# A change to a kernel

A Trainium2 kernel in raw Bass. Each change is traced through the code before it is run; then its result is given, and at the end why.

## The inputs

From the reference program:

~~~python
kernel_name = 'mk_conv_seq_d2_conv_nchw64_r2_2a6a9c'
~~~

The reference program's inputs, by name, type and shape:

~~~text
x: float32 [8, 32, 128, 128]
L0_conv_conv_w: float32 [72, 32]
L0_conv_bn_gamma: float32 [72]
L0_conv_bn_beta: float32 [72]
L0_conv_bn_mean: float32 [72]
L0_conv_bn_var: float32 [72]
L0_conv_lamb_l: float32 [32]
L0_conv_lamb_h: float32 [32]
L0_conv_inside_all: float32 [32, 1, 1]
L1_conv_w1: float32 [32, 32, 20, 20]
~~~

## The kernel

This version passes the check below. Parts that the changes do not touch are left out, as marked.

~~~python
from contextlib import ExitStack
import numpy as np
import concourse.bass as bass
from concourse import mybir
N, C, H = 8, 32, 128
MODES = 20
GROUPS, TAPS = 8, 9
J, Q, S = 4, 3, 2
SQ = S * Q
IDX = SQ + 2
FN = 32
YC = 2 * FN
KT = TAPS + 1
KROWS = GROUPS * TAPS + 2
KPAD = 80
PLANE = SQ * MODES
NB1 = MODES + 1
WIDE = SQ * NB1
ND, NA, NB = 2 * WIDE, 3 * SQ * 8, 4 * WIDE
NTAB = ND + NA + NB
NTERM = 9
NROW = NB
TROWS = 32 + KT
HALF = 33
NW = 2 * HALF
NF = MODES + 1
TRIPLES = 12
BPAD = 32
REACH = 4
LOWER = 12
EARLY = 2
SUMMED = 5
FRONT = EARLY + 1
LATE = N - EARLY + 2
O_LT = 0
O_RU = 2 * YC
O_BAS = O_RU + 4 * FN
O_BT = O_BAS + 384
O_TW = O_BT + N * N
O_LH = O_TW + NW
O_TURN = O_LH + 3 * H
NC128 = O_TURN + S * Q * C + 14
P_A, P_B = 0, C
P_ONE = 2 * C
P_GAMMA, P_BETA, P_MEAN, P_VAR = (P_ONE + 1 + i for i in range(4))
P_PICK = P_VAR + 1
NPAR = P_PICK + 64
# ... lines 48 to 50 left out
def column(s, b):
    return b if s == 0 else (MODES - b) % MODES
# ... lines 53 to 55 left out
def channel_order():
    return np.arange(C).reshape(2, C // 4, 2).transpose(0, 2, 1).reshape(-1)
def blur_matrix(n):
    k = gaussian()
    m = np.zeros((n, n))
    for o in range(n):
        for i in range(2 * REACH + 1):
            m[o, min(max(o + i - REACH, 0), n - 1)] += k[i]
    return m
def constants():
    th = 2 * np.pi / H
# ... lines 67 to 122 left out
    taps = np.concatenate([d.reshape(KT, J, ND), f.reshape(KT, J, NA), e.reshape(KT, J, NB)], 2)
# ... lines 124 to 128 left out
    rows = blur_matrix(H)
    tw = (tw.reshape(128, H) @ rows.T)[:, kept] * (0.5 / (H * H))
    tw[:, HALF] = 0
    lh = np.zeros((3, 128, H))
    for s in range(3):
        for a in range(MODES + 1):
            lh[s, s * NF + a] = rows @ np.cos(th * h * a)
            lh[s, 64 + s * NF + a] = rows @ np.sin(th * h * a)
    wide = np.zeros((128, NC128), np.float32)
    order = np.arange(C).reshape(C // 2, 2).T.reshape(-1)
    lt = lt.reshape(H // 2, 2, YC).reshape(H // 2, -1)
    wide[:, O_LT:O_RU] = np.concatenate([lt, lt])
    wide[:, O_RU:O_BAS] = ru.reshape(H, -1)
    wide[:, O_BAS:O_BAS + 3 * WIDE] = basis.reshape(1, -1)
    wide[:, O_BT:O_TW] = blur_matrix(N).T.reshape(1, -1)
    wide[:, O_TW:O_LH] = tw
    wide[:, O_LH:O_TURN] = lh.reshape(3, 128, H // 2, 2).transpose(1, 0, 3, 2).reshape(128, -1)
    for s in range(S):
        for q in range(Q):
            at = O_TURN + (s * Q + (q if s == 0 else Q - 1 - q)) * C
# ... lines 149 to 152 left out
def hartley_conv_kernel(nc, x, wide, taps_table, params, conv_wt, mix_w, out):
    fp32 = mybir.dt.float32
    ALU = mybir.AluOpType
    ACT = mybir.ActivationFunctionType
    AX = mybir.AxisListType
    UNITS = 2
    HC = C // 2
    G1 = 8
    NG1 = C // G1
    def view(ap, *dims):
        return bass.AP(tensor=ap.tensor, offset=ap.offset, ap=[ap.ap[0], *[list(d) for d in dims]])
    def from_(n, least):
        return not isinstance(n, int) or n >= least
    ctx = ExitStack()
    with ctx:
        def sb(name, shape):
            return ctx.enter_context(nc.sbuf_tensor(name, shape, fp32))
        def sem(name):
            return ctx.enter_context(nc.semaphore(name))
        x_ring = sb("x_ring", [128, 2, C // 2, 2, H])
        k_wide = sb("k_wide", [128, NC128])
# ... lines 174 to 187 left out
        parts = sb("parts", [128, 2, 2, Q * MODES])
# ... lines 189 to 191 left out
        mixin_a = sb("mixin_a", [128, Q * MODES, J, 3, FRONT])
        mixin_b = sb("mixin_b", [128, Q * MODES, J, 3, LATE])
        mixed = sb("mixed", [Q * C, FRONT + LATE, S * J, BPAD])
        modes = sb("modes", [128, 2, (C + 2) * NF + 1])
        cols = sb("cols", [128, 2, TRIPLES, NW])
        rows = sb("rows", [128, 2, C // 2, 2, H])
        ps = ctx.enter_context(nc.psum_tensor("ps", [128, 8, 512], fp32))
        consts_in, params_in, table_in, rest_in = map(
# ... lines 200 to 206 left out
        coef_done, coef_used, f_step, parts_done, spread_done, acc_done, last_share = map(
            sem, ("coef_done", "coef_used", "f_step", "parts_done", "spread_done", "acc_done", "last_share"))
        zeroed, mixin_dve, mixin_act, mixin_pool, mix_done, mixed_act, mixed_dve, fixed = map(
            sem, ("zeroed", "mixin_dve", "mixin_act", "mixin_pool", "mix_done", "mixed_act", "mixed_dve", "fixed"))
        gaps_zero, turned, modes_act, modes_dve, t_done, cols_act, cols_dve = map(
            sem, ("gaps_zero", "turned", "modes_act", "modes_dve", "t_done", "cols_act", "cols_dve"))
        f_done, rows_act, rows_dve = map(sem, ("f_done", "rows_act", "rows_dve"))
        out_done = [sem(f"out_done{i}") for i in range(2)]
        B_DATA, B_LF, B_COEF = 4, 5, 6
        B_T, B_F = 3, (5, 6, 7)
        B_IDLE = 3
        B_TURN, B_MIX_A, B_MIX_B = 1, 0, (0, 7, 0)
        F_LINKS = 7
        WPART = S * Q * MODES // 8
        def const(offset, *dims):
            return view(k_wide[:, offset:offset + 1], *dims)
        block = ctx.enter_context(nc.Block())
        CHUNKS = [(s, r, 6 if s == 0 else 5) for s in range(3) for r in range(2)]
        PLACED = (1, 1, 2, 2, 3, 3)
        ROUND = 3
        SHARE = blur_matrix(N)
        def row_bank(n, k):
            return B_F[k % 2] if n < EARLY else B_F[k % 3]
        def row_bank_before(n, k):
            for back in range(n * 6 + k - 1, -1, -1):
                if row_bank(back // 6, back % 6) == row_bank(n, k):
                    return back // 6, back % 6
        def modes_kept_act(n):
            return 2 * (n + 1) if n < EARLY else EARLY + n + 1
        def modes_kept_dve(n):
            return max(n + 1 - EARLY, 0)
        def cols_kept_act(n):
            return n + 2
        def cols_kept_dve(n):
            return n
        def mixed_slot(n):
            return n if n < EARLY else n + 1
        def raw_slot(m):
            return EARLY if m == SUMMED else FRONT + LATE - N + m
        def shares(n):
            return [m for m in range(SUMMED, N) if SHARE[n, m]]
        def fixes(n):
            return sum(len(shares(k)) for k in range(n + 1))
        @block.sync
        def _(sp):
# ... lines 252 to 271 left out
            for g in range(NG1):
                load(1, g)
            sp.dma_start(k_wide[:, O_BAS:O_TW], wide[:, O_BAS:O_TW]).then_inc(basis_in, 16)
            for n in range(2, N):
                for g in range(NG1):
# ... lines 277 to 279 left out
                if n == 5:
                    sp.dma_start(k_wide[:, O_TW:], wide[:, O_TW:]).then_inc(rest_in, 16)
            by_pair = out.rearrange("n (k g) h w -> n k (g h w)", g=2).rearrange("n k (q e) -> n q k e", e=2 * H)
            for n in range(N):
                for s in range(3):
                    sp.wait_ge(rows_act, n * ROUND + PLACED[2 * s])
                    sp.wait_ge(rows_dve, n * ROUND + PLACED[2 * s])
                    sp.dma_start(by_pair[n, :, s:HC:3, :],
                                 rows[:, n % 2, s:HC:3, :, :].rearrange("q k r w -> q k (r w)")
                                 ).then_inc(out_done[n % 2], 16)
            for u in range(2):
                sp.wait_ge(out_done[u], 48 * (N // 2))
        @block.tensor
        def _(pe):
            def keep_busy(count, bank=0):
                for _ in range(count):
                    nc.tensor.matmul(ps[:, bank, 0:256], idle[:, 0:128], idle[:, :], start=True, stop=True)
# ... lines 297 to 325 left out
            def filter_logits(n):
                if n == 0:
                    pe.wait_ge(params_in, 32)
                else:
                    pe.wait_ge(kb_done, n)
                pe.wait_ge(data_out, n + 1)
                nc.tensor.matmul(ps[0:GROUPS * TAPS, B_LF, 0:1], conv_sb[:, :], data[0:C, n % 2, 0, 0, 0:1],
                                 start=True, stop=True).then_inc(lf_done, 1)
# ... lines 334 to 337 left out
            def coefficients(n):
                if n == 0:
                    pe.wait_ge(table_in, 32)
                else:
                    pe.wait_ge(coef_used, n)
                pe.wait_ge(kb_done, n + 1)
                for j in range(J):
                    for part, size in ((0, ND + NA), (1, NB)):
                        rows_in = slice(32 * part, 32 * part + KT)
                        last = nc.tensor.matmul(ps[32 * j:32 * j + 32, B_COEF + part, 0:size],
                                                kb[rows_in, n % 2, :], table[rows_in, j * NROW:j * NROW + size],
                                                start=True, stop=True)
                last.then_inc(coef_done, 1)
# ... lines 351 to 355 left out
            for n in range(1, N):
# ... lines 357 to 364 left out
                pick_taps(n - 1)
            def mix(mixin, count, place, bs):
                for b in bs:
                    bank, at = place(b)
                    for q in range(Q):
                        for s in range(S):
                            last = nc.tensor.matmul(
                                view(ps[q * C:(q + 1) * C, bank, at:at + 1], (1, 2 * J * count)),
                                w_sb[:, (s * Q + q) * MODES + b, :],
                                mixin[:, q * MODES + b, :, 1 - s:3 - s, :], start=(s == 0), stop=(s == 1))
                return last
            def mix_early(bs):
                return mix(mixin_a, FRONT, lambda b: (B_MIX_A, b * 2 * J * FRONT), bs)
            def mix_late(part):
                pe.wait_ge(mixin_act, 2)
                pe.wait_ge(mixin_pool, 2)
                pe.wait_ge(mixin_dve, 1)
                if part == 2:
                    pe.wait_ge(mixed_act, 2)
                mix(mixin_b, LATE, lambda b: (B_MIX_B[part], b % 8 * 2 * J * LATE),
                    range(part * 8, min(part * 8 + 8, MODES))).then_inc(mix_done, 1)
            coefficients(N - 2)
            stage2(N - 1)
            pe.wait_ge(weights_in, 8 * 16)
            pe.wait_ge(mixin_act, 1)
            pe.wait_ge(mixin_pool, 1)
            mix_early(range(8))
            filter_logits(N - 1)
            mix_early(range(8, MODES)).then_inc(mix_done, 1)
            pick_taps(N - 1)
            keep_busy(1, B_IDLE)
            coefficients(N - 1)
            pe.wait_ge(rest_in, 16)
            def turn(n):
                pe.wait_ge(mixed_act, 1)
                if n:
                    pe.wait_ge(fixed, fixes(n))
                if n == 0:
                    pe.wait_ge(gaps_zero, 1)
                else:
                    pe.wait_ge(modes_act, modes_kept_act(n - 1))
                    pe.wait_ge(modes_dve, modes_kept_dve(n - 1))
                for s in range(S):
                    for j in range(J):
                        here = [q for q in range(Q) if (Q * j + q <= MODES // 2 if s == 0
                                                        else 0 < Q * j + q < MODES // 2)]
                        a = Q * j + here[0] if s == 0 else MODES - (Q * j + here[-1])
                        first = here[0] if s == 0 else Q - 1 - here[-1]
                        size = len(here) * C
                        for quad in range(4):
                            to = a + quad % 2
                            bank, slot = (0, to) if to < LOWER else (1, to - LOWER)
                            last = nc.tensor.matmul(
                                ps[32 * quad:32 * quad + 32, B_TURN + bank, slot * C:slot * C + size],
                                mixed[:, mixed_slot(n), s * J + j, :],
                                k_wide[0:Q * C, O_TURN + (s * Q + first) * C:O_TURN + (s * Q + first) * C + size],
                                start=True, stop=True)
                last.then_inc(turned, 1)
            def to_columns(n):
                u = n % 2
                pe.wait_ge(modes_act, modes_kept_act(n))
                pe.wait_ge(modes_dve, modes_kept_dve(n))
                if n:
                    pe.wait_ge(cols_act, cols_kept_act(n - 1))
                    pe.wait_ge(cols_dve, cols_kept_dve(n - 1))
                for t in range(TRIPLES):
                    first = t // 6 * HC + t % 6 * 3
                    for half in (slice(0, 64), slice(64, 128)):
                        last = nc.tensor.matmul(ps[half, B_T + t // 6, (t % 6) * NW:(t % 6 + 1) * NW],
                                                modes[half, u, first * NF:first * NF + 64],
                                                k_wide[half, O_TW:O_TW + NW], start=True, stop=True)
                    if t in (5, TRIPLES - 1):
                        last.then_inc(t_done, 1)
            def to_rows(n, part):
                u = n % 2
                if part == 0:
                    pe.wait_ge(cols_act, cols_kept_act(n))
                    pe.wait_ge(cols_dve, cols_kept_dve(n))
                for k in range(3 * part, 3 * part + 3):
                    s, r, nt = CHUNKS[k]
                    before = row_bank_before(n, k)
                    if before:
                        pe.wait_ge(rows_act if before[1] % 2 == 0 else rows_dve, before[0] * ROUND + PLACED[before[1]])
                    for g in range(2):
                        last = nc.tensor.matmul(ps[64 * g:64 * g + 64, row_bank(n, k), 0:nt * NW],
                                                const(O_LH + s * H + r * H // 2, (1, H // 2)),
                                                cols[:, u, 6 * g:6 * g + nt, :], start=True, stop=True)
                    last.then_inc(f_done, 1)
            turn(0)
            keep_busy(2, B_IDLE)
            to_columns(0)
            turn(1)
            pe.wait_ge(coef_used, N)
            to_rows(0, 0)
            to_columns(1)
            to_rows(0, 1)
            for part in range(3):
                mix_late(part)
            to_rows(1, 0)
            turn(2)
            to_rows(1, 1)
            to_columns(2)
            turn(3)
            for n in range(EARLY, N):
# ... lines 469 to 471 left out
                if n + 2 < N:
                    turn(n + 2)
                to_rows(n, 1)
        def place_modes(copy, bank, u):
            lo, size = (0, LOWER) if bank == 0 else (LOWER, NF - LOWER)
            return copy(view(modes[:, u, lo:lo + 1], (NF, C), (1, size)),
                        view(ps[:, B_TURN + bank, 0:1], (1, C), (C, size)))
        def place_rows(copy, n, k):
            s, r, nt = CHUNKS[k]
            return copy(view(rows[:, n % 2, s, r, 0:1], (3 * 2 * H, nt), (H - HALF, 2), (1, HALF)),
                        view(ps[:, row_bank(n, k), 0:1], (NW, nt), (HALF, 2), (1, HALF)))
        def unmix(copy, bank, b0, nb, first, count):
            row, step = S * J * BPAD, 2 * J * count
            copy(view(mixed[:, first, 0, b0:b0 + 1], (BPAD, J), (row, count), (1, nb)),
                 view(ps[0:Q * C, bank, 0:1], (2 * count, J), (1, count), (step, nb)))
            skip = 0
            if b0 == 0:
                skip = 1
                copy(view(mixed[:, first, J, 0:1], (BPAD, J), (row, count)),
                     view(ps[0:Q * C, bank, count:count + 1], (2 * count, J), (1, count)))
            top, at = MODES - b0 - skip, count + skip * step
            return copy(view(mixed[:, first, J, top:top + 1], (BPAD, J), (row, count), (-1, nb - skip)),
                        view(ps[0:Q * C, bank, at:at + 1], (2 * count, J), (1, count), (step, nb - skip)))
        def place_parts(copy, mixin, j, n0, count, source, step):
            part = slice(C * j, C * j + C)
            size = mixin.shape[-1]
            return copy(view(mixin[part, 0, j, 0, n0:n0 + 1], (size, 2), (J * 3 * size, Q * MODES), (1, count)),
                        view(source[part], (Q * MODES, 2), (1, Q * MODES), (step, count)))
        def place_minus(negate, mixin, j, n0, count, source, step):
            part = slice(C * j, C * j + C)
            size = mixin.shape[-1]
            return negate(view(mixin[part, 0, j, 2, n0:n0 + 1], (J * 3 * size, Q * MODES), (1, count)),
                          view(source[part], (1, Q * MODES), (step, count)))
        @block.scalar
        def _(act):
# ... lines 507 to 521 left out
            nc.scalar.activation(bn[:, 1:2], bn[:, 0:1], ACT.Sqrt).then_inc(root_done, 1)
            def negate(out, in_):
                return nc.scalar.mul(out, in_, -1.0)
            for n in range(N - 1):
                taps(n)
            act.wait_ge(acc_done, SUMMED)
            act.wait_ge(zeroed, 1)
            for j in range(J):
                place_minus(negate, mixin_a, j, 0, EARLY, acc[:, 0, 0:1], PLANE)
            act.wait_ge(parts_done, SUMMED + 1)
            for j in range(J):
                last = place_minus(negate, mixin_a, j, EARLY, 1, parts[:, SUMMED % 2, 0, 0:1], 0)
            last.then_inc(mixin_act, 1)
            for j in range(J):
                last = place_minus(negate, mixin_b, j, 0, N - EARLY, acc[:, EARLY, 0:1], PLANE)
            last.then_inc(mixin_act, 1)
            taps(N - 1)
            act.wait_ge(zeroed, 2)
            act.wait_ge(mix_done, 1)
            unmix(nc.scalar.copy, B_MIX_A, 0, MODES, 0, FRONT).then_inc(mixed_act, 1)
            def modes_step(n):
                act.wait_ge(turned, n + 1)
                if n >= 2:
                    act.wait_ge(t_done, n * 2 - 2)
                place_modes(nc.scalar.copy, 0, n % 2).then_inc(modes_act, 1)
                if n < EARLY:
                    place_modes(nc.scalar.copy, 1, n % 2).then_inc(modes_act, 1)
            def cols_step(n):
                act.wait_ge(t_done, n * 2 + 1)
                nc.scalar.copy(cols[:, n % 2, 0:6, :], ps[:, B_T, 0:6 * NW]).then_inc(cols_act, 1)
                if n == 0:
                    act.wait_ge(t_done, n * 2 + 2)
                    nc.scalar.copy(cols[:, n % 2, 6:TRIPLES, :], ps[:, B_T + 1, 0:(TRIPLES - 6) * NW]).then_inc(cols_act, 1)
            def rows_step(n, chunks):
                if n >= 2:
                    act.wait_ge(out_done[n % 2], n // 2 * 48)
                for k in chunks:
                    act.wait_ge(f_done, n * 6 + k + 1)
                    place_rows(nc.scalar.copy, n, k).then_inc(rows_act, 1)
            act.wait_ge(zeroed, 3)
            modes_step(0)
            cols_step(0)
            modes_step(1)
            rows_step(0, (0, 2))
            cols_step(1)
            rows_step(0, (4,))
            act.wait_ge(mix_done, 2)
            unmix(nc.scalar.copy, B_MIX_B[0], 0, 8, FRONT, LATE).then_inc(mixed_act, 1)
            act.wait_ge(mix_done, 4)
            unmix(nc.scalar.copy, B_MIX_B[2], 16, MODES - 16, FRONT, LATE).then_inc(mixed_act, 1)
            rows_step(1, (0, 2))
            modes_step(2)
            rows_step(1, (4,))
            cols_step(2)
            modes_step(3)
            for n in range(EARLY, N):
                rows_step(n, (0, 2))
                if n + 1 < N:
                    cols_step(n + 1)
                if n + 2 < N:
                    modes_step(n + 2)
                rows_step(n, (4,))
        @block.vector
        def _(dve):
            tt, tr = nc.vector.tensor_tensor, nc.vector.tensor_reduce
            nc.vector.memset(idle[:, :], 0.5).then_inc(idle_ready, 1)
            def prepare():
                col = lambda at: par[:, at:at + 1]
                nc.vector.memset(tap_tanh[:, :], 1.0).then_inc(setup, 1)
                dve.wait_ge(params_in, 32)
                nc.vector.tensor_scalar(bn[:, 0:1], col(P_VAR), 1e-5, None, ALU.add).then_inc(setup, 1)
                nc.vector.scalar_tensor_tensor(tap_gain[:, :], par[:, P_A:P_A + C], col(P_ONE), par[:, P_B:P_B + C],
                                               op0=ALU.add, op1=ALU.mult).then_inc(gains_done, 1)
# ... lines 595 to 603 left out
            def turn_y(n, unit):
                dve.wait_ge(s1_done, n * NG1 + 2 * unit + 2)
                if n >= 2 and unit == 0:
                    dve.wait_ge(s2_done, n - 1)
                half = C // 2
                nc.vector.transpose(
                    view(y_sb[:, n % 2, unit * half, 0, 0:1], (1, half * YC)),
                    view(ps[:, 2 * unit, 0:1], (1, half * YC))).then_inc(y_ready, 1)
            def turn_data(n):
                dve.wait_ge(s2_done, n + 1)
                if n >= 2:
                    dve.wait_ge(lf_done, n - 1)
                nc.vector.transpose(
                    view(data[:, n % 2, 0, 0, 0:1], (FN, 2), (2 * FN, IDX), (1, FN)),
                    view(ps[:, B_DATA, 0:1], (C * IDX, 2), (1, IDX), (IDX, C))).then_inc(data_out, 1)
# ... lines 619 to 636 left out
            def combine_edges(m):
                base = m * F_LINKS
                dve.wait_ge(f_step, base + 1)
                tr(coef_a[:, :], prod_a[:, :, :], AX.X, ALU.add).then_inc(f_step, 1)
                dve.wait_ge(f_step, base + 2)
                tt(view(terms[:, 6, 0:1], (NB1, 3 * SQ), (1, NB1)), view(coef_a[:, 0:1], (1, 3 * SQ), (0, NB1)),
                   const(O_BAS, (NB1, 3 * SQ), (1, NB1)), ALU.mult).then_inc(f_step, 1)
            def combine_sum(m):
# ... lines 645 to 663 left out
                for part, op in ((0, ALU.subtract), (1, ALU.add)):
                    last = tt(view(parts[:, m % 2, part, 0:1], (MODES, Q), (1, MODES)), low, high, op)
                last.then_inc(parts_done, 1)
            def fix(n):
                for i, m in enumerate(shares(n)):
                    if i:
                        dve.wait_ge(fixed, fixes(n - 1) + i)
                    nc.vector.scalar_tensor_tensor(
                        mixed[:, mixed_slot(n), :, :], mixed[:, raw_slot(m), :, :], float(SHARE[n, m]),
                        mixed[:, mixed_slot(n), :, :], op0=ALU.mult, op1=ALU.add).then_inc(fixed, 1)
            turn_y(0, 0)
            turn_y(0, 1)
            prepare()
            for n in range(1, N):
# ... lines 678 to 682 left out
                    dve.wait_ge(basis_in, 16)
                if n >= 2:
                    combine_edges(n - 2)
                    combine_sum(n - 2)
                turn_y(n, 1)
            combine_products(N - 2)
            turn_data(N - 1)
            for quad in range(4):
                bank, slot = (1, NF - 1 - LOWER) if quad % 2 == 0 else (0, 0)
                last = nc.vector.memset(ps[32 * quad:32 * quad + 32, B_TURN + bank, slot * C:slot * C + C], 0.0)
            last.then_inc(gaps_zero, 1)
            combine_edges(N - 2)
            combine_sum(N - 2)
            dve.wait_ge(mixed_act, 1)
            fix(1)
            combine_products(N - 1)
            combine_edges(N - 1)
            combine_sum(N - 1)
            dve.wait_ge(parts_done, N)
            dve.wait_ge(zeroed, 1)
            def negate(out, in_):
                return nc.vector.tensor_scalar(out, in_, -1.0, None, ALU.mult)
            for j in range(J):
                last = place_parts(nc.vector.tensor_copy, mixin_b, j, LATE - 1, 1, parts[:, (N - 1) % 2, 0, 0:1], 0)
                if j % 2 == 0:
                    last = place_minus(negate, mixin_b, j, LATE - 1, 1, parts[:, (N - 1) % 2, 0, 0:1], 0)
            last.then_inc(mixin_dve, 1)
            def modes_step(n):
                if n < EARLY:
                    return
                dve.wait_ge(turned, n + 1)
                dve.wait_ge(t_done, n * 2 - 2)
                place_modes(nc.vector.tensor_copy, 1, n % 2).then_inc(modes_dve, 1)
            def cols_step(n):
                dve.wait_ge(t_done, n * 2 + 2)
                nc.vector.tensor_copy(cols[:, n % 2, 6:TRIPLES, :],
                                      ps[:, B_T + 1, 0:(TRIPLES - 6) * NW]).then_inc(cols_dve, 1)
            def rows_step(n, chunks):
                if n >= 2:
                    dve.wait_ge(out_done[n % 2], n // 2 * 48)
                for k in chunks:
                    dve.wait_ge(f_done, n * 6 + k + 1)
                    place_rows(nc.vector.tensor_copy, n, k).then_inc(rows_dve, 1)
            dve.wait_ge(zeroed, 3)
            rows_step(0, (1,))
            cols_step(1)
            rows_step(0, (3, 5))
            dve.wait_ge(mix_done, 3)
            unmix(nc.vector.tensor_copy, B_MIX_B[1], 8, 8, FRONT, LATE).then_inc(mixed_dve, 1)
            dve.wait_ge(mixed_dve, 1)
            dve.wait_ge(mixed_act, 3)
            fix(2)
            rows_step(1, (1,))
            fix(3)
            modes_step(2)
            rows_step(1, (3, 5))
            cols_step(2)
            modes_step(3)
            for n in range(EARLY, N):
                if n + 2 < N:
                    fix(n + 2)
                rows_step(n, (1,))
                if n + 1 < N:
                    cols_step(n + 1)
                if n + 2 < N:
                    modes_step(n + 2)
                rows_step(n, (3, 5))
        @block.gpsimd
        def _(pool):
            tt = nc.gpsimd.tensor_tensor
            nc.gpsimd.memset(mixin_a[:, :, :, :, :], 0.0)
            nc.gpsimd.memset(mixin_b[:, :, :, :, :], 0.0).then_inc(zeroed, 1)
            nc.gpsimd.memset(mixed[:, :, :, :], 0.0).then_inc(zeroed, 1)
            nc.gpsimd.memset(modes[:, :, :], 0.0)
            nc.gpsimd.memset(rows[:, :, :, :, :], 0.0).then_inc(zeroed, 1)
            pool.wait_ge(basis_in, 16)
            def spread_step(n):
# ... lines 760 to 769 left out
                tt(acc[:, :, :], acc[:, :, :], spread[:, :, :], ALU.add).then_inc(acc_done, 1)
            def negate(out, in_):
                return nc.gpsimd.tensor_scalar(out, in_, -1.0, None, ALU.mult)
            for n in range(SUMMED):
                spread_step(n)
            pool.wait_ge(acc_done, SUMMED)
            pool.wait_ge(zeroed, 1)
            for j in range(J):
                place_parts(nc.gpsimd.tensor_copy, mixin_a, j, 0, EARLY, acc[:, 0, 0:1], PLANE)
            pool.wait_ge(parts_done, SUMMED + 1)
            for j in range(J):
                last = place_parts(nc.gpsimd.tensor_copy, mixin_a, j, EARLY, 1, parts[:, SUMMED % 2, 0, 0:1], 0)
            last.then_inc(mixin_pool, 1)
            for j in range(J):
                place_parts(nc.gpsimd.tensor_copy, mixin_b, j, 0, N - EARLY, acc[:, EARLY, 0:1], PLANE)
            pool.wait_ge(parts_done, N - 1)
            for j in range(J):
                place_parts(nc.gpsimd.tensor_copy, mixin_b, j, LATE - 2, 1, parts[:, N % 2, 0, 0:1], 0)
                place_minus(negate, mixin_b, j, LATE - 2, 1, parts[:, N % 2, 0, 0:1], 0)
            pool.wait_ge(parts_done, N)
            for j in (1, 3):
                last = place_minus(negate, mixin_b, j, LATE - 1, 1, parts[:, (N - 1) % 2, 0, 0:1], 0)
            last.then_inc(mixin_pool, 1)
def kernel(**inputs):
    import concourse.bacc as bacc
    from concourse.bass_utils import run_bass_kernel_spmd
    wide, table = constants()
# ... lines 797 to 807 left out
        at, own = slice(g * TAPS, (g + 1) * TAPS), slice(g * C // GROUPS, (g + 1) * C // GROUPS)
# ... lines 809 to 814 left out
    for part in range(2):
# ... lines 816 to 819 left out
    for at, k in ((P_GAMMA, "bn_gamma"), (P_BETA, "bn_beta"), (P_MEAN, "bn_mean"), (P_VAR, "bn_var")):
# ... lines 821 to 830 left out
    args = [nc.dram_tensor(k, a.shape, mybir.dt.from_np(a.dtype), kind="ExternalInput").ap()
            for k, a in arrays.items()]
    out = nc.dram_tensor("out", (N, C, H, H), mybir.dt.float32, kind="ExternalOutput").ap()
# ... lines 834 to 837 left out
~~~

## The check

Each version is built for the chip and then run in the instruction-level simulator with its race detector on. The run must end, and the outputs must be finite and agree with the reference within bounds. A version can fail by a data race, a semaphore race, a deadlock, NaN or inf, wrong values, a read of memory that it has not written, or a refusal by the build. The simulator fills memory that was never written with NaN and refuses most reads of bytes that still belong to an earlier tile.

## Change 1, to the kernel above

~~~diff
--- before.py
+++ after.py
@@ -24,7 +24,8 @@
 HALF = 33
 NW = 2 * HALF
 NF = MODES + 1
-TRIPLES = 12
+PAIRS, SLOT = C // 2, 64
+PBANK = 7
 BPAD = 32
 REACH = 4
 LOWER = 12
@@ -38,7 +39,7 @@
 O_BT = O_BAS + 384
 O_TW = O_BT + N * N
 O_LH = O_TW + NW
-O_TURN = O_LH + 3 * H
+O_TURN = O_LH + H
 NC128 = O_TURN + S * Q * C + 14
 P_A, P_B = 0, C
 P_ONE = 2 * C
@@ -129,11 +130,9 @@
     rows = blur_matrix(H)
     tw = (tw.reshape(128, H) @ rows.T)[:, kept] * (0.5 / (H * H))
     tw[:, HALF] = 0
-    lh = np.zeros((3, 128, H))
-    for s in range(3):
-        for a in range(MODES + 1):
-            lh[s, s * NF + a] = rows @ np.cos(th * h * a)
-            lh[s, 64 + s * NF + a] = rows @ np.sin(th * h * a)
+    lh = np.zeros((2, 2, BPAD, H))
+    for a in range(NF):
+        lh[:, 0, a], lh[:, 1, a] = rows @ np.cos(th * h * a), rows @ np.sin(th * h * a)
     wide = np.zeros((128, NC128), np.float32)
     order = np.arange(C).reshape(C // 2, 2).T.reshape(-1)
     lt = lt.reshape(H // 2, 2, YC).reshape(H // 2, -1)
@@ -142,7 +141,7 @@
     wide[:, O_BAS:O_BAS + 3 * WIDE] = basis.reshape(1, -1)
     wide[:, O_BT:O_TW] = blur_matrix(N).T.reshape(1, -1)
     wide[:, O_TW:O_LH] = tw
-    wide[:, O_LH:O_TURN] = lh.reshape(3, 128, H // 2, 2).transpose(1, 0, 3, 2).reshape(128, -1)
+    wide[:, O_LH:O_TURN] = lh.reshape(128, H // 2, 2).transpose(0, 2, 1).reshape(128, -1)
     for s in range(S):
         for q in range(Q):
             at = O_TURN + (s * Q + (q if s == 0 else Q - 1 - q)) * C
@@ -192,8 +191,8 @@
         mixin_a = sb("mixin_a", [128, Q * MODES, J, 3, FRONT])
         mixin_b = sb("mixin_b", [128, Q * MODES, J, 3, LATE])
         mixed = sb("mixed", [Q * C, FRONT + LATE, S * J, BPAD])
-        modes = sb("modes", [128, 2, (C + 2) * NF + 1])
-        cols = sb("cols", [128, 2, TRIPLES, NW])
+        modes = sb("modes", [128, 2, C * SLOT])
+        cols = sb("cols", [128, 2, PAIRS, NW])
         rows = sb("rows", [128, 2, C // 2, 2, H])
         ps = ctx.enter_context(nc.psum_tensor("ps", [128, 8, 512], fp32))
         consts_in, params_in, table_in, rest_in = map(
@@ -213,32 +212,32 @@
         f_done, rows_act, rows_dve = map(sem, ("f_done", "rows_act", "rows_dve"))
         out_done = [sem(f"out_done{i}") for i in range(2)]
         B_DATA, B_LF, B_COEF = 4, 5, 6
-        B_T, B_F = 3, (5, 6, 7)
+        B_T, B_F = (3, 4, 2), ((5, 6), (7, 0))
+        O_TAIL = (NF - LOWER) * C
         B_IDLE = 3
-        B_TURN, B_MIX_A, B_MIX_B = 1, 0, (0, 7, 0)
+        B_TURN, B_MIX_A, B_MIX_B = 1, (0, 7), (0, 7, 0)
+        O_LOWER = 512 - LOWER * C
         F_LINKS = 7
         WPART = S * Q * MODES // 8
         def const(offset, *dims):
             return view(k_wide[:, offset:offset + 1], *dims)
         block = ctx.enter_context(nc.Block())
-        CHUNKS = [(s, r, 6 if s == 0 else 5) for s in range(3) for r in range(2)]
-        PLACED = (1, 1, 2, 2, 3, 3)
-        ROUND = 3
+        GROUPS_N = 4
         SHARE = blur_matrix(N)
-        def row_bank(n, k):
-            return B_F[k % 2] if n < EARLY else B_F[k % 3]
-        def row_bank_before(n, k):
-            for back in range(n * 6 + k - 1, -1, -1):
-                if row_bank(back // 6, back % 6) == row_bank(n, k):
-                    return back // 6, back % 6
+        def row_banks(n, m):
+            return B_F[0] if n == 1 or m % 2 == 0 else B_F[1]
+        def row_banks_before(n, m):
+            for back in range(n * GROUPS_N + m - 1, -1, -1):
+                if row_banks(back // GROUPS_N, back % GROUPS_N) == row_banks(n, m):
+                    return back + 1
         def modes_kept_act(n):
-            return 2 * (n + 1) if n < EARLY else EARLY + n + 1
+            return n + 2
         def modes_kept_dve(n):
-            return max(n + 1 - EARLY, 0)
-        def cols_kept_act(n):
-            return n + 2
-        def cols_kept_dve(n):
             return n
+        def column_pairs(part):
+            return range(part * PBANK, min((part + 1) * PBANK, PAIRS))
+        def column_at(p):
+            return p % PBANK * NW + (O_TAIL if p >= 2 * PBANK else 0)
         def mixed_slot(n):
             return n if n < EARLY else n + 1
         def raw_slot(m):
@@ -281,14 +280,15 @@
                     sp.dma_start(k_wide[:, O_TW:], wide[:, O_TW:]).then_inc(rest_in, 16)
             by_pair = out.rearrange("n (k g) h w -> n k (g h w)", g=2).rearrange("n k (q e) -> n q k e", e=2 * H)
             for n in range(N):
-                for s in range(3):
-                    sp.wait_ge(rows_act, n * ROUND + PLACED[2 * s])
-                    sp.wait_ge(rows_dve, n * ROUND + PLACED[2 * s])
-                    sp.dma_start(by_pair[n, :, s:HC:3, :],
-                                 rows[:, n % 2, s:HC:3, :, :].rearrange("q k r w -> q k (r w)")
+                for piece in range(2):
+                    sp.wait_ge(rows_act, n * GROUPS_N + 2 * piece + 2)
+                    sp.wait_ge(rows_dve, n * GROUPS_N + 2 * piece + 2)
+                    ks = slice(piece * HC // 2, (piece + 1) * HC // 2)
+                    sp.dma_start(by_pair[n, :, ks, :],
+                                 rows[:, n % 2, ks, :, :].rearrange("q k r w -> q k (r w)")
                                  ).then_inc(out_done[n % 2], 16)
             for u in range(2):
-                sp.wait_ge(out_done[u], 48 * (N // 2))
+                sp.wait_ge(out_done[u], 32 * (N // 2))
         @block.tensor
         def _(pe):
             def keep_busy(count, bank=0):
@@ -374,34 +374,41 @@
                                 mixin[:, q * MODES + b, :, 1 - s:3 - s, :], start=(s == 0), stop=(s == 1))
                 return last
             def mix_early(bs):
-                return mix(mixin_a, FRONT, lambda b: (B_MIX_A, b * 2 * J * FRONT), bs)
+                return mix(mixin_a, FRONT, lambda b: (B_MIX_A[b // 10], b % 10 * 2 * J * FRONT), bs)
             def mix_late(part):
                 pe.wait_ge(mixin_act, 2)
                 pe.wait_ge(mixin_pool, 2)
-                pe.wait_ge(mixin_dve, 1)
-                if part == 2:
-                    pe.wait_ge(mixed_act, 2)
+                pe.wait_ge(mixin_dve, 2)
+                if part < 2:
+                    pe.wait_ge(rows_act, GROUPS_N)
+                    pe.wait_ge(rows_dve, GROUPS_N)
+                else:
+                    pe.wait_ge(mixed_act, 3)
                 mix(mixin_b, LATE, lambda b: (B_MIX_B[part], b % 8 * 2 * J * LATE),
                     range(part * 8, min(part * 8 + 8, MODES))).then_inc(mix_done, 1)
             coefficients(N - 2)
             stage2(N - 1)
+            keep_busy(2, B_IDLE)
+            filter_logits(N - 1)
             pe.wait_ge(weights_in, 8 * 16)
             pe.wait_ge(mixin_act, 1)
             pe.wait_ge(mixin_pool, 1)
-            mix_early(range(8))
-            filter_logits(N - 1)
-            mix_early(range(8, MODES)).then_inc(mix_done, 1)
+            pe.wait_ge(mixin_dve, 1)
+            mix_early(range(7))
             pick_taps(N - 1)
-            keep_busy(1, B_IDLE)
+            mix_early(range(7, 10)).then_inc(mix_done, 1)
+            mix_early(range(10, 13))
             coefficients(N - 1)
+            mix_early(range(13, MODES)).then_inc(mix_done, 1)
             pe.wait_ge(rest_in, 16)
             def turn(n):
-                pe.wait_ge(mixed_act, 1)
+                pe.wait_ge(mixed_act, 2)
                 if n:
                     pe.wait_ge(fixed, fixes(n))
                 if n == 0:
                     pe.wait_ge(gaps_zero, 1)
                 else:
+                    pe.wait_ge(cols_act, 2 * n)
                     pe.wait_ge(modes_act, modes_kept_act(n - 1))
                     pe.wait_ge(modes_dve, modes_kept_dve(n - 1))
                 for s in range(S):
@@ -413,9 +420,9 @@
                         size = len(here) * C
                         for quad in range(4):
                             to = a + quad % 2
-                            bank, slot = (0, to) if to < LOWER else (1, to - LOWER)
+                            bank, at = (0, O_LOWER + to * C) if to < LOWER else (1, (to - LOWER) * C)
                             last = nc.tensor.matmul(
-                                ps[32 * quad:32 * quad + 32, B_TURN + bank, slot * C:slot * C + size],
+                                ps[32 * quad:32 * quad + 32, B_TURN + bank, at:at + size],
                                 mixed[:, mixed_slot(n), s * J + j, :],
                                 k_wide[0:Q * C, O_TURN + (s * Q + first) * C:O_TURN + (s * Q + first) * C + size],
                                 start=True, stop=True)
@@ -425,44 +432,46 @@
                 pe.wait_ge(modes_act, modes_kept_act(n))
                 pe.wait_ge(modes_dve, modes_kept_dve(n))
                 if n:
-                    pe.wait_ge(cols_act, cols_kept_act(n - 1))
-                    pe.wait_ge(cols_dve, cols_kept_dve(n - 1))
-                for t in range(TRIPLES):
-                    first = t // 6 * HC + t % 6 * 3
-                    for half in (slice(0, 64), slice(64, 128)):
-                        last = nc.tensor.matmul(ps[half, B_T + t // 6, (t % 6) * NW:(t % 6 + 1) * NW],
-                                                modes[half, u, first * NF:first * NF + 64],
-                                                k_wide[half, O_TW:O_TW + NW], start=True, stop=True)
-                    if t in (5, TRIPLES - 1):
-                        last.then_inc(t_done, 1)
-            def to_rows(n, part):
+                    pe.wait_ge(cols_act, 2 * n)
+                    pe.wait_ge(cols_dve, n)
+                for part in (2, 1, 0):
+                    for p in column_pairs(part):
+                        at = column_at(p)
+                        last = nc.tensor.matmul(ps[:, B_T[part], at:at + NW], modes[:, u, p * 2 * SLOT:(p + 1) * 2 * SLOT],
+                                                k_wide[:, O_TW:O_TW + NW], start=True, stop=True)
+                    last.then_inc(t_done, 1)
+            def to_rows(n, piece):
                 u = n % 2
-                if part == 0:
-                    pe.wait_ge(cols_act, cols_kept_act(n))
-                    pe.wait_ge(cols_dve, cols_kept_dve(n))
-                for k in range(3 * part, 3 * part + 3):
-                    s, r, nt = CHUNKS[k]
-                    before = row_bank_before(n, k)
+                if piece == 0:
+                    pe.wait_ge(cols_act, 2 * n + 2)
+                    pe.wait_ge(cols_dve, n + 1)
+                for r in range(2):
+                    m = 2 * piece + r
+                    before = row_banks_before(n, m)
                     if before:
-                        pe.wait_ge(rows_act if before[1] % 2 == 0 else rows_dve, before[0] * ROUND + PLACED[before[1]])
+                        pe.wait_ge(rows_act, before)
+                        pe.wait_ge(rows_dve, before)
                     for g in range(2):
-                        last = nc.tensor.matmul(ps[64 * g:64 * g + 64, row_bank(n, k), 0:nt * NW],
-                                                const(O_LH + s * H + r * H // 2, (1, H // 2)),
-                                                cols[:, u, 6 * g:6 * g + nt, :], start=True, stop=True)
+                        for half in range(2):
+                            own = slice(64 * half, 64 * half + 64)
+                            first = g * 8 + 4 * piece
+                            last = nc.tensor.matmul(ps[64 * g:64 * g + 64, row_banks(n, m)[half], 0:4 * NW],
+                                                    k_wide[own, O_LH + r * H // 2:O_LH + (r + 1) * H // 2],
+                                                    cols[own, u, first:first + 4, :], start=True, stop=True)
                     last.then_inc(f_done, 1)
             turn(0)
             keep_busy(2, B_IDLE)
             to_columns(0)
+            to_rows(0, 0)
             turn(1)
-            pe.wait_ge(coef_used, N)
-            to_rows(0, 0)
+            to_rows(0, 1)
+            mix_late(0)
             to_columns(1)
-            to_rows(0, 1)
-            for part in range(3):
-                mix_late(part)
+            mix_late(1)
             to_rows(1, 0)
+            mix_late(2)
+            to_rows(1, 1)
             turn(2)
-            to_rows(1, 1)
             to_columns(2)
             turn(3)
             for n in range(EARLY, N):
@@ -472,14 +481,18 @@
                 if n + 2 < N:
                     turn(n + 2)
                 to_rows(n, 1)
-        def place_modes(copy, bank, u):
-            lo, size = (0, LOWER) if bank == 0 else (LOWER, NF - LOWER)
-            return copy(view(modes[:, u, lo:lo + 1], (NF, C), (1, size)),
-                        view(ps[:, B_TURN + bank, 0:1], (1, C), (C, size)))
-        def place_rows(copy, n, k):
-            s, r, nt = CHUNKS[k]
-            return copy(view(rows[:, n % 2, s, r, 0:1], (3 * 2 * H, nt), (H - HALF, 2), (1, HALF)),
-                        view(ps[:, row_bank(n, k), 0:1], (NW, nt), (HALF, 2), (1, HALF)))
+        def place_modes(copy, half, u):
+            own = slice(64 * half, 64 * half + 64)
+            return copy(view(modes[own, u, half * BPAD:half * BPAD + 1], (SLOT, C), (1, NF)),
+                        view(ps[own, B_TURN, O_LOWER:O_LOWER + 1], (1, C), (C, NF)))
+        def place_cols(copy, part, u):
+            pairs = column_pairs(part)
+            at = column_at(pairs[0])
+            return copy(cols[:, u, pairs[0]:pairs[-1] + 1, :], ps[:, B_T[part], at:at + len(pairs) * NW])
+        def place_rows(copy, n, m, half):
+            k = 4 * (m // 2) * 2 + half
+            return copy(view(rows[:, n % 2, k, m % 2, 0:1], (2 * 2 * H, 4), (H - HALF, 2), (1, HALF)),
+                        view(ps[:, row_banks(n, m)[half], 0:1], (NW, 4), (HALF, 2), (1, HALF)))
         def unmix(copy, bank, b0, nb, first, count):
             row, step = S * J * BPAD, 2 * J * count
             copy(view(mixed[:, first, 0, b0:b0 + 1], (BPAD, J), (row, count), (1, nb)),
@@ -529,58 +542,61 @@
             for j in range(J):
                 place_minus(negate, mixin_a, j, 0, EARLY, acc[:, 0, 0:1], PLANE)
             act.wait_ge(parts_done, SUMMED + 1)
-            for j in range(J):
-                last = place_minus(negate, mixin_a, j, EARLY, 1, parts[:, SUMMED % 2, 0, 0:1], 0)
+            for j in (1, 2):
+                last = place_parts(nc.scalar.copy, mixin_a, j, EARLY, 1, parts[:, SUMMED % 2, 0, 0:1], 0)
+                if j == 1:
+                    last = place_minus(negate, mixin_a, j, EARLY, 1, parts[:, SUMMED % 2, 0, 0:1], 0)
             last.then_inc(mixin_act, 1)
+            taps(N - 1)
             for j in range(J):
                 last = place_minus(negate, mixin_b, j, 0, N - EARLY, acc[:, EARLY, 0:1], PLANE)
             last.then_inc(mixin_act, 1)
-            taps(N - 1)
             act.wait_ge(zeroed, 2)
             act.wait_ge(mix_done, 1)
-            unmix(nc.scalar.copy, B_MIX_A, 0, MODES, 0, FRONT).then_inc(mixed_act, 1)
+            unmix(nc.scalar.copy, B_MIX_A[0], 0, 10, 0, FRONT).then_inc(mixed_act, 1)
+            act.wait_ge(mix_done, 2)
+            unmix(nc.scalar.copy, B_MIX_A[1], 10, 10, 0, FRONT).then_inc(mixed_act, 1)
             def modes_step(n):
                 act.wait_ge(turned, n + 1)
                 if n >= 2:
-                    act.wait_ge(t_done, n * 2 - 2)
+                    act.wait_ge(t_done, 3 * (n - 1))
                 place_modes(nc.scalar.copy, 0, n % 2).then_inc(modes_act, 1)
-                if n < EARLY:
+                if n == 0:
                     place_modes(nc.scalar.copy, 1, n % 2).then_inc(modes_act, 1)
             def cols_step(n):
-                act.wait_ge(t_done, n * 2 + 1)
-                nc.scalar.copy(cols[:, n % 2, 0:6, :], ps[:, B_T, 0:6 * NW]).then_inc(cols_act, 1)
-                if n == 0:
-                    act.wait_ge(t_done, n * 2 + 2)
-                    nc.scalar.copy(cols[:, n % 2, 6:TRIPLES, :], ps[:, B_T + 1, 0:(TRIPLES - 6) * NW]).then_inc(cols_act, 1)
-            def rows_step(n, chunks):
-                if n >= 2:
-                    act.wait_ge(out_done[n % 2], n // 2 * 48)
-                for k in chunks:
-                    act.wait_ge(f_done, n * 6 + k + 1)
-                    place_rows(nc.scalar.copy, n, k).then_inc(rows_act, 1)
+                act.wait_ge(t_done, 3 * n + 1)
+                place_cols(nc.scalar.copy, 2, n % 2).then_inc(cols_act, 1)
+                act.wait_ge(t_done, 3 * n + 3)
+                place_cols(nc.scalar.copy, 0, n % 2).then_inc(cols_act, 1)
+            def rows_step(n, ms):
+                if n >= 2:
+                    act.wait_ge(out_done[n % 2], n // 2 * 32)
+                for m in ms:
+                    act.wait_ge(f_done, n * GROUPS_N + m + 1)
+                    place_rows(nc.scalar.copy, n, m, 0).then_inc(rows_act, 1)
             act.wait_ge(zeroed, 3)
             modes_step(0)
             cols_step(0)
+            rows_step(0, (0, 1))
             modes_step(1)
-            rows_step(0, (0, 2))
+            rows_step(0, (2, 3))
+            act.wait_ge(mix_done, 3)
+            unmix(nc.scalar.copy, B_MIX_B[0], 0, 8, FRONT, LATE).then_inc(mixed_act, 1)
             cols_step(1)
-            rows_step(0, (4,))
-            act.wait_ge(mix_done, 2)
-            unmix(nc.scalar.copy, B_MIX_B[0], 0, 8, FRONT, LATE).then_inc(mixed_act, 1)
-            act.wait_ge(mix_done, 4)
+            rows_step(1, (0, 1))
+            act.wait_ge(mix_done, 5)
             unmix(nc.scalar.copy, B_MIX_B[2], 16, MODES - 16, FRONT, LATE).then_inc(mixed_act, 1)
-            rows_step(1, (0, 2))
+            rows_step(1, (2, 3))
             modes_step(2)
-            rows_step(1, (4,))
             cols_step(2)
             modes_step(3)
             for n in range(EARLY, N):
-                rows_step(n, (0, 2))
+                rows_step(n, (0, 1))
                 if n + 1 < N:
                     cols_step(n + 1)
                 if n + 2 < N:
                     modes_step(n + 2)
-                rows_step(n, (4,))
+                rows_step(n, (2, 3))
         @block.vector
         def _(dve):
             tt, tr = nc.vector.tensor_tensor, nc.vector.tensor_reduce
@@ -671,6 +687,8 @@
                     nc.vector.scalar_tensor_tensor(
                         mixed[:, mixed_slot(n), :, :], mixed[:, raw_slot(m), :, :], float(SHARE[n, m]),
                         mixed[:, mixed_slot(n), :, :], op0=ALU.mult, op1=ALU.add).then_inc(fixed, 1)
+            def negate(out, in_):
+                return nc.vector.tensor_scalar(out, in_, -1.0, None, ALU.mult)
             turn_y(0, 0)
             turn_y(0, 1)
             prepare()
@@ -683,70 +701,73 @@
                     dve.wait_ge(basis_in, 16)
                 if n >= 2:
                     combine_edges(n - 2)
-                    combine_sum(n - 2)
+                    if n < N - 1:
+                        combine_sum(n - 2)
                 turn_y(n, 1)
+            combine_sum(SUMMED)
+            turn_data(N - 1)
+            dve.wait_ge(parts_done, SUMMED + 1)
+            dve.wait_ge(zeroed, 1)
+            place_parts(nc.vector.tensor_copy, mixin_a, 0, EARLY, 1, parts[:, SUMMED % 2, 0, 0:1], 0)
+            place_minus(negate, mixin_a, 0, EARLY, 1, parts[:, SUMMED % 2, 0, 0:1], 0).then_inc(mixin_dve, 1)
             combine_products(N - 2)
-            turn_data(N - 1)
             for quad in range(4):
-                bank, slot = (1, NF - 1 - LOWER) if quad % 2 == 0 else (0, 0)
-                last = nc.vector.memset(ps[32 * quad:32 * quad + 32, B_TURN + bank, slot * C:slot * C + C], 0.0)
+                bank, at = (1, (NF - 1 - LOWER) * C) if quad % 2 == 0 else (0, O_LOWER)
+                last = nc.vector.memset(ps[32 * quad:32 * quad + 32, B_TURN + bank, at:at + C], 0.0)
             last.then_inc(gaps_zero, 1)
             combine_edges(N - 2)
             combine_sum(N - 2)
-            dve.wait_ge(mixed_act, 1)
-            fix(1)
             combine_products(N - 1)
             combine_edges(N - 1)
             combine_sum(N - 1)
             dve.wait_ge(parts_done, N)
-            dve.wait_ge(zeroed, 1)
-            def negate(out, in_):
-                return nc.vector.tensor_scalar(out, in_, -1.0, None, ALU.mult)
             for j in range(J):
                 last = place_parts(nc.vector.tensor_copy, mixin_b, j, LATE - 1, 1, parts[:, (N - 1) % 2, 0, 0:1], 0)
                 if j % 2 == 0:
                     last = place_minus(negate, mixin_b, j, LATE - 1, 1, parts[:, (N - 1) % 2, 0, 0:1], 0)
             last.then_inc(mixin_dve, 1)
+            dve.wait_ge(mixed_act, 2)
+            fix(1)
             def modes_step(n):
-                if n < EARLY:
-                    return
                 dve.wait_ge(turned, n + 1)
-                dve.wait_ge(t_done, n * 2 - 2)
+                if n >= 2:
+                    dve.wait_ge(t_done, 3 * (n - 1))
                 place_modes(nc.vector.tensor_copy, 1, n % 2).then_inc(modes_dve, 1)
             def cols_step(n):
-                dve.wait_ge(t_done, n * 2 + 2)
-                nc.vector.tensor_copy(cols[:, n % 2, 6:TRIPLES, :],
-                                      ps[:, B_T + 1, 0:(TRIPLES - 6) * NW]).then_inc(cols_dve, 1)
-            def rows_step(n, chunks):
-                if n >= 2:
-                    dve.wait_ge(out_done[n % 2], n // 2 * 48)
-                for k in chunks:
-                    dve.wait_ge(f_done, n * 6 + k + 1)
-                    place_rows(nc.vector.tensor_copy, n, k).then_inc(rows_dve, 1)
+                dve.wait_ge(t_done, 3 * n + 2)
+                place_cols(nc.vector.tensor_copy, 1, n % 2).then_inc(cols_dve, 1)
+            def rows_step(n, ms):
+                if n >= 2:
+                    dve.wait_ge(out_done[n % 2], n // 2 * 32)
+                for m in ms:
+                    dve.wait_ge(f_done, n * GROUPS_N + m + 1)
+                    place_rows(nc.vector.tensor_copy, n, m, 1).then_inc(rows_dve, 1)
             dve.wait_ge(zeroed, 3)
-            rows_step(0, (1,))
+            cols_step(0)
+            rows_step(0, (0, 1))
+            modes_step(1)
+            rows_step(0, (2, 3))
             cols_step(1)
-            rows_step(0, (3, 5))
-            dve.wait_ge(mix_done, 3)
+            dve.wait_ge(mix_done, 4)
             unmix(nc.vector.tensor_copy, B_MIX_B[1], 8, 8, FRONT, LATE).then_inc(mixed_dve, 1)
+            rows_step(1, (0, 1, 2))
             dve.wait_ge(mixed_dve, 1)
-            dve.wait_ge(mixed_act, 3)
+            dve.wait_ge(mixed_act, 4)
             fix(2)
-            rows_step(1, (1,))
+            rows_step(1, (3,))
             fix(3)
             modes_step(2)
-            rows_step(1, (3, 5))
             cols_step(2)
             modes_step(3)
             for n in range(EARLY, N):
                 if n + 2 < N:
                     fix(n + 2)
-                rows_step(n, (1,))
+                rows_step(n, (0, 1))
                 if n + 1 < N:
                     cols_step(n + 1)
                 if n + 2 < N:
                     modes_step(n + 2)
-                rows_step(n, (3, 5))
+                rows_step(n, (2, 3))
         @block.gpsimd
         def _(pool):
             tt = nc.gpsimd.tensor_tensor
@@ -777,9 +798,9 @@
             for j in range(J):
                 place_parts(nc.gpsimd.tensor_copy, mixin_a, j, 0, EARLY, acc[:, 0, 0:1], PLANE)
             pool.wait_ge(parts_done, SUMMED + 1)
-            for j in range(J):
-                last = place_parts(nc.gpsimd.tensor_copy, mixin_a, j, EARLY, 1, parts[:, SUMMED % 2, 0, 0:1], 0)
-            last.then_inc(mixin_pool, 1)
+            place_minus(negate, mixin_a, 2, EARLY, 1, parts[:, SUMMED % 2, 0, 0:1], 0)
+            place_parts(nc.gpsimd.tensor_copy, mixin_a, 3, EARLY, 1, parts[:, SUMMED % 2, 0, 0:1], 0)
+            place_minus(negate, mixin_a, 3, EARLY, 1, parts[:, SUMMED % 2, 0, 0:1], 0).then_inc(mixin_pool, 1)
             for j in range(J):
                 place_parts(nc.gpsimd.tensor_copy, mixin_b, j, 0, N - EARLY, acc[:, EARLY, 0:1], PLANE)
             pool.wait_ge(parts_done, N - 1)
~~~

### Trace

1. Hunks in order.
- Constants: `TRIPLES` goes; `PAIRS, SLOT = 16, 64`, `PBANK = 7`; `O_TURN = O_LH + H`.
- `constants()`: `lh` becomes four 32-row blocks (cos, sin, cos, sin).
- `modes` and `cols` are resized.
- PSUM map: `B_T = (3, 4, 2)`, `B_F = ((5, 6), (7, 0))`, `B_MIX_A = (0, 7)`, `O_LOWER`, `O_TAIL`; helpers are rewritten.
- `sync`: two output pieces of 32 counts per image instead of three of 48.
- PE: `mix_early` over two banks, reordered around `coefficients(N - 1)`; `turn`, `to_columns`, `to_rows` rewritten; the wait on `coef_used` at N before `to_rows` removed.
- Copy helpers, ACT, DVE and Pool: new shares of `mixin_a`, new counts on `mixed_act`, `mixin_dve`, `t_done`, `rows_*`.

2. Layout of the new modes. `O_LOWER = 512 - 384 = 128`, so `turn` fills bank 1 columns 128..511 and bank 2 columns 0..287. `place_modes` reads 21*32 = 672 contiguous words from column 128 of bank 1, ending at bank 2 column 287. ACT takes partitions 0..63 and DVE 64..127, so concurrent reads fall in different quadrants, which the Trainium skill's PSUM page allows. Slot columns 0..20 receive the lower half and 32..52 the upper; Pool's memset of `modes` covers the rest, and `zeroed` at 3 precedes the copies. The unwritten corners are column 256 of bank 2 (quads 0, 2) and column 128 of bank 1 (quads 1, 3); the `gaps_zero` memsets match those addresses.

3. Columns. Part 0 is pairs 0..6 in bank 3 (462 words), part 1 pairs 7..13 in bank 4, part 2 pairs 14, 15 in bank 2 from column 288 to 419. Can the tail in bank 2 meet `turn`? `turn(n)` waits `cols_act` at 2*n, and each ACT `cols_step` gives 2, so the tail of image n-1 has been read. `to_columns(n)` waits modes counts n+2 and n, matching two ACT increments for image 0 and one each afterwards, and one DVE increment from image 1. Closed.

4. Rows. A pair's 128 stationary columns put slot 2p on partitions 0..63 and slot 2p+1 on 64..127; cos and sin rows sit at 0 and 32 within each half, as `lh` does. The two halves are different row tiles, but they write `row_banks(n, m)[0]` and `[1]`, separate banks. `place_rows` writes k = 8*piece + half, step 2, four times: k 0..7 then 8..15, matching `ks`. Output waits are 4*n+2 and 4*n+4 on both engines, and reuse waits n//2*32. Closed.

5. Bank reuse with the late mix. `mix_late(0)` and `mix_late(1)` (banks 0, 7) wait for four rows on both engines, all of image 0. `mix_late(2)` (bank 0) waits `mixed_act` at 3. Image 1 uses only (5, 6). Image 2's m=1 takes (7, 0) with a rows wait of only 4; is the late unmix done? `turn(2)` waits on `fixed`, and `fix(2)` follows `mixed_dve` at 1 and `mixed_act` at 4. Closed.

6. The removed `pe.wait_ge(coef_used, N)`: `to_rows(0, 0)` writes banks 6 and 7, formerly coefficients. It waits `cols_dve` at 1, an increment DVE issues after `combine_sum(N - 1)` and its `parts_done` wait at N. That chain stands in for the removed wait for rows.

7. The early mix, however, now also uses a coefficient bank. The allocation is `B_MIX_A[b // 10], b % 10 * 2 * J * FRONT`: b = 10..19 go to bank 7, 24 columns each, 0..239, on partitions 0..95. The coefficients go to `ps[32 * j:32 * j + 32, B_COEF + part, 0:size]` with `B_COEF = 6`; part 1 is bank 7, columns 0..NB-1, NB = 4*126 = 504, on partitions 0..127. Bytes overlap.

8. PE order is `coefficients(N - 2)`, ..., `mix_early(range(10, 13))`, `coefficients(N - 1)`, `mix_early(range(13, MODES))`. Is the first bank-7 mix ordered behind the reader of `coefficients(6)`? Its waits are `weights_in`, `mixin_act` 1, `mixin_pool` 1 and `mixin_dve` 1. DVE increments `mixin_dve` the first time before it issues `combine_products(N - 2)`. The body of `combine_products` is left out, but that call follows the increment in the program, and the protocol for these banks is `coef_used`, which `coefficients(n)` itself waits on. No printed wait on `coef_used` at 7 stands before b = 10. The left-out body of `pick_taps` could contain a wait, but the tap path runs through ACT's `taps`.

9. Suppose such a hidden wait covered b = 10..12. Then `coefficients(7)` still writes bank 7 columns 0..503 with `start=True`, replacing the mixed values of b = 10..12 in columns 0..71 before ACT unmixes them: ACT waits `mix_done` at 2, which comes only after b = 19. Next, `mix_early(range(13, MODES))` writes columns 72..239 of bank 7 directly after `coefficients(7)`, with no wait between them at all. The only coefficients in bank 7 are those just produced for `combine_products(N - 1)`; the read cannot precede `coef_done`, and PE does not wait for `coef_used` at 8. So PE writes the bytes and bank that the combining side reads, unordered. This one is all in printed lines but for the reader's body.

10. Could a later wait rescue it? `turn(0)` waits `mixed_act` at 2, after the damage. ACT's unmix of bank 7 is likewise unordered against the coefficient reader. A deadlock is not formed: `coefficients(7)` needs `coef_used` 7, which DVE reaches without anything from the second mix.

11. Remaining places. `mixin_a` shares: ACT does parts j = 1, 2 and minus 1; Pool minus 2 and both for 3; DVE both for 0: every j is covered and PE waits on all three engines. The SBUF growth is about 12 KiB per partition; the total cannot be formed because several tensors are left out.

12. Forecast: the unordered PE writes to bank 7 against the coefficient readers are a race on every schedule and are met first. Wrong numbers from the overwritten modes 10..12 and the spoilt coefficients would follow if the race went unreported. A data race is expected.

Verdict before the run: it fails with a data race (chance of passing: 5 in 100).

### Result

The version failed with a data race.

~~~text
PsumBankConflict: PSUM bank conflict (core 0): PE WRITE(ps) and the earlier DVE READ(ps) both use PSUM bank 7, partitions 0-31, and nothing orders them: the earlier instruction is DVE instruction #111 and engine PE is only synchronized with DVE instructions through #107.
Prior Instruction I-2111 : DVE TensorTensor out=[dt.float32@terms_set+252:[[1134, 128], [1, 504]]] in=[dt.float32@data_set+384:[[1024, 128], [32, 4], [0, 6], [1, 21]], dt.float32@ps_set+3584:[[4096, 128], [1, 504]]] op=AluOpType.mult  update:S[coef_used]++1
Current Instruction I-801 :  PE Matmult out=[dt.float32@ps_set+3584:[[4096, 32], [1, 24]]] in=[dt.float32@mixin_a_set+363:[[2160, 128], [9, 4], [1, 6]], dt.float32@w_sb_set+320:[[3840, 128], [1, 32]]] start_tensor_calc=True stop_tensor_calc=False tile_size=(128, 32) tile_position=(0, 0) 
~~~

## Trying a fix

Steps 7 and 8 found it. `mixin_a_set+363` is 10*36+3 and `w_sb_set+320` is 10*32: `b = 10`, s = 0. DVE #111 is the bank-7 read of `combine_products(N - 2)`. Bank 3, already idle there for `keep_busy`, avoids both coefficient banks.

~~~diff
--- before.py
+++ after.py
@@ -216,5 +216,5 @@
         O_TAIL = (NF - LOWER) * C
         B_IDLE = 3
-        B_TURN, B_MIX_A, B_MIX_B = 1, (0, 7), (0, 7, 0)
+        B_TURN, B_MIX_A, B_MIX_B = 1, (0, 3), (0, 7, 0)
         O_LOWER = 512 - LOWER * C
         F_LINKS = 7
~~~

Modes 10 to 19 leave bank 7, so neither `combine_products(N - 2)` nor `coefficients(N - 1)` meets them. PE already writes bank 3 in `keep_busy(2, B_IDLE)` before them, and the next writes there follow `turn(0)`, which waits for `mixed_act` at 2. They take columns 0..239. The remaining risk is a later fault in the rewritten column, row or output steps that this early stop hid; their printed counts agree. Chance of passing: 85 in 100.

The patched version passed the check.

The run confirms that no unordered access is left in the early mix and that no later fault was hidden; the patched version was not run on a chip. The patch cures the fault and adds no wait. It gives up only bank 7 for modes 10 to 19; the two-bank split stays. That DVE #111 belongs to `combine_products(N - 2)` was a likely reading, since that body is left out.

## Why change 1 failed

The rule is that TensorE and VectorE must be ordered on one bank and quadrant; the message and the Trainium skill's PSUM page give it. Before the change, all 480 early columns stayed in bank 0, away from the coefficients.

A chip would be harmed: PE may overwrite unread coefficients or collide, and `coefficients(N - 1)` overwrites modes 10 to 12 before ACT reads them (not run).

The trace in hindsight. Steps 7 and 8 decided it: the overlap in bank 7, and `mixin_dve` being incremented before `combine_products(N - 2)`. The message settles step 8's doubt about a wait hidden in `pick_taps`: PE had reached only #107. Step 9's second fault follows from printed order and is gone in the patched version, whose early modes use banks 0 and 3. Steps 8 to 10 rest partly on the left-out `combine_products`. So does step 6, for the claim that `cols_dve` replaces the removed wait; the patched version passed without that wait, which bears step 6 out.

To carry over. When a matmul output is moved to another PSUM bank, list every other user of that bank. Check that the write is ordered behind the last earlier reader on another engine; here a wait for `coef_used` at 7 would do that, and `mixin_dve` at 1 does not. Check also that no later writer, here `coefficients(N - 1)`, reaches the output before it has been read, and that such a writer's own data is not overwritten before its reader is done.
